# A change to a kernel

A Trainium2 kernel in raw Bass. Each change is traced through the code before it is run; then its result is given, and at the end why.

## The inputs

From the reference program:

~~~python
kernel_name = 'mk_sandwich_d2_jaxref_r8_11ab31'
~~~

The reference program's inputs, by name, type and shape:

~~~text
L0_attn_resid: float32 [1, 1024, 512]
L0_attn_Wq: float32 [512, 512]
L0_attn_Wk: float32 [512, 128]
L0_attn_Wv: float32 [512, 128]
L0_attn_Wo: float32 [512, 512]
L0_ffn_qweight_gu: uint32 [64, 2752]
L0_ffn_qzeros_gu: uint32 [4, 344]
L0_ffn_scales_gu: float32 [4, 2752]
L0_ffn_g_idx_gu: int32 [512]
L0_ffn_qweight_down: uint32 [172, 512]
L0_ffn_qzeros_down: uint32 [10, 64]
L0_ffn_scales_down: float32 [10, 512]
L0_ffn_g_idx_down: int32 [1376]
L1_attn_w_q: float32 [512, 4096]
L1_attn_w_k: float32 [512, 1024]
L1_attn_w_v: float32 [512, 1024]
L1_attn_w_o: float32 [4096, 512]
L1_ffn_W_base: float32 [512, 512]
L1_ffn_b_base: float32 [512]
L1_ffn_W_router: float32 [8, 512]
L1_ffn_lora_A: float32 [8, 16, 512]
L1_ffn_lora_B: float32 [8, 512, 16]
~~~

## The kernel

This version passes the check below. Parts that the changes do not touch are left out, as marked.

~~~python
from contextlib import ExitStack, contextmanager
import concourse.bass as bass
import concourse.mybir as mybir
F32 = mybir.dt.float32
F32R = mybir.dt.float32r
I32 = mybir.dt.int32
U32 = mybir.dt.uint32
ALU = mybir.AluOpType
ACT = mybir.ActivationFunctionType
AX = mybir.AxisListType
P = 128
T = 1024
D = 512
KT = D // P
TB = T // P
HALF = 512
EPS = 1e-5
MASKED = 1e30
HEADS = 32
KV = 8
GH = HEADS // KV
DH0 = D // HEADS
# ... lines 23 to 32 left out
class Core:
    def __init__(self, nc, ctx):
        self.nc, self.own = nc, []
        self.banks = [ctx.enter_context(nc.psum_tensor(f"bank{i}", [P, HALF], F32)) for i in range(4)]
        self.slots = [ctx.enter_context(nc.psum_tensor(f"slot{i}", [P, 2 * HALF], F32)) for i in range(2)]
    def sem(self, name):
        handle = self.nc.alloc_semaphore(name=name)
        self.own.append(handle)
        return handle
    @contextmanager
    def stage(self, name):
        before, self.own = self.own, []
        with ExitStack() as ctx:
            yield lambda n, shape, dt=F32: ctx.enter_context(self.nc.sbuf_tensor(f"{name}_{n}", shape, dt))
# ... lines 47 to 200 stand in the diff
    def __init__(self, core, name, consts, x_src, x_dst, out, ready, tiles, turned_to=None, turn_banks=None, keep=None):
        self.ident, _, self.eps, _ = consts
        self.keep = keep
        self.src = x_src.rearrange("(b p) d -> b p d", p=P)
        self.dst = None if x_dst is None else x_dst.rearrange("(b p) d -> b p d", p=P)
        self.out, self.ready, self.turn_banks, self.turned_to = out, ready, turn_banks, turned_to
        self.x, self.y, self.xn, self.small = tiles
        small = lambda n, i: self.small[:, n * TB * 6 + i * TB:n * TB * 6 + (i + 1) * TB]
        self.stats = [self.small[:, 2 * TB * 6 + i * TB * 6:2 * TB * 6 + (i + 1) * TB * 6].rearrange("p (b s) -> p b s", s=6) for i in range(2)]
        self.mv = [self.small[:, i * TB * 6:i * TB * 6 + 2 * TB].rearrange("p (b s) -> p b s", s=2) for i in range(2)]
        self.std = [small(i, 2) for i in range(2)]
        self.rstd = [small(i, 3) for i in range(2)]
        self.shift = [small(i, 4) for i in range(2)]
        sem = lambda n: core.sem(f"{name}_{n}")
        self.x_loaded = [sem(f"x_loaded{i}") for i in range(self.RING)]
        self.stored = [sem(f"stored{i}") for i in range(self.RING)]
        self.summed = [sem(f"summed{i}") for i in range(2)]
        self.spread = [sem(f"spread{i}") for i in range(2)]
        self.rooted = [sem(f"rooted{i}") for i in range(2)]
        self.inverted = [sem(f"inverted{i}") for i in range(2)]
        self.shifted = [sem(f"shifted{i}") for i in range(2)]
        self.y_ready, self.x_ready, self.xn_ready = sem("y_ready"), sem("x_ready"), sem("xn_ready")
        self.turned, self.hi, self.lo = sem("turned"), sem("hi"), sem("lo")
# ... lines 224 to 227 left out
                sb("xn", [P, 2, D])[:, :, :], sb("small", [P, Seam.SMALL])[:, :])
# ... lines 229 to 243 left out
    def gpsimd(self, pool, b):
# ... lines 245 to 247 left out
        to = self.x[:, r, :] if self.keep is None else self.keep[:, b, :]
        pool.tensor_tensor(to, self.y[:, r, :], self.shift[0][:, b:b + 1].to_broadcast([P, D]),
                           ALU.add).then_inc(self.x_ready, 1)
    def root(self, act, i, b):
        act.wait_ge(self.spread[i], b + 1)
        act.activation(self.std[i][:, b:b + 1], self.mv[i][:, b, 1:2], ACT.Sqrt, bias=self.eps[:, 0:1]).then_inc(self.rooted[i], 1)
    def scalar(self, act, s):
        last = self.turned_to is None
# ... lines 256 to 260 left out
        if 0 <= b < TB:
# ... lines 262 to 264 left out
            act.activation(self.xn[:, b % 2, :], self.y[:, b % self.RING, :], ACT.Identity, scale=self.rstd[1][:, b:b + 1],
                           bias=self.shift[1][:, b:b + 1]).then_inc(self.xn_ready, 1)
# ... lines 267 to 273 left out
    def statistics(self, dve, i, b, x):
        dve.bn_stats(self.stats[i][:, b, :], x).then_inc(self.summed[i], 1)
        dve.wait_ge(self.summed[i], b + 1)
        dve.bn_aggr(self.mv[i][:, b, :], self.stats[i][:, b, :]).then_inc(self.spread[i], 1)
# ... lines 278 to 284 left out
    def vector(self, dve, s):
        last = self.turned_to is None
# ... lines 287 to 293 left out
        if not last and 0 <= b < TB:
            dve.wait_ge(self.hi, b + 1)
            cols = slice(b * P, (b + 1) * P)
            dve.tensor_tensor(self.turned_to[1][:, :, cols], self.turn_banks[b % 2][:, :].rearrange("p (k t) -> p k t", k=KT),
                              self.turned_to[0][:, :, cols].bitcast(F32), ALU.subtract).then_inc(self.lo, 1)
        if s < TB:
            r = s % self.RING
            self.inverse(dve, 0, s)
            dve.wait_ge(self.x_loaded[r], 16 * (s // self.RING + 1))
            if s >= self.RING:
                dve.wait_ge(self.x_ready, s - self.RING + 1)
                if not last:
                    dve.wait_ge(self.xn_ready, s - self.RING + 1)
            dve.wait_ge(self.inverted[0], s + 1)
            dve.scalar_tensor_tensor(self.y[:, r, :], self.out(s), self.rstd[0][:, s:s + 1], self.x[:, r, :],
                                     ALU.mult, ALU.add).then_inc(self.y_ready, 1)
# ... lines 310 to 313 left out
    def tensor(self, pe, b):
        pe.wait_ge(self.xn_ready, b + 1)
# ... lines 316 to 318 left out
            t = pe.transpose(self.turn_banks[b % 2][:, k * P:(k + 1) * P], self.xn[:, b % 2, k * P:(k + 1) * P], self.ident[:, :])
        t.then_inc(self.turned, 1)
def products(pe, out, pairs, start=True, stop=True):
    for n, (w, m) in enumerate(pairs):
        mm = pe.matmul(out, w, m, start=start and n == 0, stop=stop and n == len(pairs) - 1)
# ... lines 324 to 413 stand in the diff
                pool.wait_ge(v_set, 1)
# ... lines 415 to 464 stand in the diff
                     scr[part, g0 * DH0:g1 * DH0, :].rearrange("(g i) t -> i g t", i=DH0)).then_inc(sem, 16)
UNITS0 = [(g, h) for g in range(KV) for h in ((0, 1) if g < KV - 1 else (1, 0))]
RING0, PT0, LEAD0 = 3, 5, 3
def layer0_order():
# ... lines 469 to 471 left out
    done = {}
# ... lines 473 to 475 left out
        done[item] = start + cost + HOP
# ... lines 477 to 485 left out
    while c_todo:
# ... lines 487 to 503 left out
        ready, _, it = min((e for e in able if e[0] <= start + 30), key=lambda e: e[1])
# ... lines 505 to 558 left out
def score_banks():
    home, after, users, at = [], [], [None] * 4, 0
    for g, h in UNITS0:
        for n in range(4 * GH):
# ... lines 563 to 565 left out
            after.append(max((users[b] for b in mine if users[b] is not None), default=None))
            for b in mine:
                users[b] = len(home) - 1
            at = (at + h + 1) % 4
# ... lines 570 to 576 stand in the diff
    DIMS = 3 * DH0
    pe_order, act_order, dve_order, pool_order, ring = layer0_order()
    s_index = {it: n for n, it in enumerate(it for it in dve_order if it[0] == "S")}
    quad = {it[1:]: n for n, it in enumerate(it for it in pe_order if it[0] == "PV")}
# ... lines 581 to 583 left out
    def score_bank(n, c0, c1):
        bank = s_home[n][0]
        return core.slots[bank // 2][:, bank % 2 * HALF + c0:bank % 2 * HALF + c1]
    with core.stage("a0") as sb:
# ... lines 588 to 591 left out
        mm = [sb(f"mm{i}", [P, P]) for i in range(2)]
# ... lines 593 to 608 left out
        with nc.Block() as block:
# ... lines 610 to 634 left out
            def _(pool):
# ... lines 636 to 639 left out
                for it in pool_order:
# ... lines 641 to 647 left out
                    if it[0] == "P":
# ... lines 649 to 653 left out
                        parts = mm[u % 2][:, 0:8 * GH].rearrange("p (s j b) -> p s j b", s=2, b=4)
# ... lines 655 to 670 left out
            def _(act):
                for it in act_order:
# ... lines 673 to 685 left out
                    elif it[0] == "T":
# ... lines 687 to 690 left out
                        act.activation(pt[n % PT][:, j, 0:w], ring_bank(it)[:, 0:w], ACT.Exp, scale=-1.0).then_inc(ring_free, 1)
                    else:
                        if u >= 2:
                            act.wait_ge(norm_done, u - 1)
                        act.activation(ctxt[u % 2][:, :, :, :].rearrange("p b j i -> p (b j i)"), ring_bank(it)[:, :],
                                       ACT.Copy).then_inc(ring_free, 1)
            @block.vector
            def _(dve):
                for it in dve_order:
                    u = it[1]
                    if it[0] == "S":
                        qb, j = it[2], it[3]
                        n, w = s_index[it], (qb + 1) * P
                        if j == 0 and qb == 4 * UNITS0[u][1] and u > LEAD0:
                            dve.wait_ge(m_ready, u - LEAD0)
                        dve.wait_ge(max_full, n + 1)
                        dve.tensor_tensor_reduce(junk[:, s_home[n][0] * HALF:s_home[n][0] * HALF + w], score_bank(n, 0, w), mask[:, T - w:T], 1.0, 3e38,
                                                 ALU.add, ALU.min, low[u % (LEAD0 + 1)][:, j, qb % 4:qb % 4 + 1]).then_inc(max_free, 1)
                    else:
                        dve.wait_ge(ring_free, ring["C", u] + 1)
                        if u >= 2:
                            dve.wait_ge(norm_done, u - 1)
                        dve.reciprocal(rsum[u % 2][:, :, :], ctxt[u % 2][:, :, :, DH0]).then_inc(rec_done, 1)
            @block.tensor
            def _(pe):
                for it in pe_order:
                    u = it[1]
                    g, h = UNITS0[u]
# ... lines 719 to 724 stand in the diff
                            pe.wait_ge(max_free, s_after[n] + 1)
                        for c0 in range(0, w, HALF):
                            c1 = min(c0 + HALF, w)
                            t = pe.matmul(score_bank(n, c0, c1), q_stack[g % QBUFS][:, h, j, qb % 4 * P:(qb % 4 + 1) * P],
# ... lines 729 to 731 left out
                    if it[0] == "PV":
# ... lines 733 to 736 left out
                        pe.wait_ge(ring_free, ring["T", u, kb, GH - 1] + 1)
# ... lines 738 to 762 left out
def attention(core, name, layer, consts, acc, xh, xl, io):
    nc = core.nc
    ident, mask, eps, ones = consts
# ... lines 766 to 826 left out
    with core.stage(name) as sb:
# ... lines 828 to 833 left out
        AJ = 2 if one else 1
        at_h, at_l, wo_h, wo_l = (io[n] for n in ("at_h", "at_l", "wo_h", "wo_l"))
        ahead_loaded = core.sem(f"{name}_ahead_loaded")
# ... lines 837 to 843 left out
            vt = sb("vt", [P, T])
            wkvh, wkvl = sb("wkvh", [P, KT, 2 * P], F32R), sb("wkvl", [P, KT, 2 * P], F32R)
        else:
            DQ = 4 * DH0
            q_stack = sb("q_stack", [DQ, GH, T], F32R)
            k_stack = sb("k_stack", [DQ, KV, T], F32R)
            v_pad = sb("v_pad", [P, TB, GH, P], F32R)
            spread = sb("spread", [P, TB, 2, GH, DH0])
            scale_of = sb("scale_of", [P, 2, HALF])
            scaled = sb("scaled", [P, 2, HALF])
# ... lines 854 to 863 left out
        w_hi = core.sem(f"{name}_w_hi")
# ... lines 865 to 870 left out
        turned = core.sem(f"{name}_turned")
# ... lines 872 to 884 left out
        W_TURN = [w for u in W_AT for w in W_AT[u]]
        W_LAST = [w for w in W_TURN if w[0] == "wo" or w[0] == "q" and w[1] < GH]
        NW = len(W_TURN)
# ... lines 888 to 1338 left out
            "wh": sb("f0_wh", [P, 2, KT, 2, P], F32R), "wl": sb("f0_wl", [P, 2, KT, 2, P], F32R),
            "dh": sb("f0_dh", [P, 2, D], F32R), "dl": sb("f0_dl", [P, 2, D], F32R),
            "shift": sb("f0_shift", [P, 1], U32),
            "raw": sb("f0_raw", [P, 2, 3 * HALF], U32), "nibble": sb("f0_nibble", [P, 2, 3 * HALF], U32)}
# ... lines 1343 to 1350 left out
def finish_layer0(core, consts, xh, xl, ctxn, wo_h, wo_l, x_src, x_dst, tables, io, zeros_scr):
    nc = core.nc
    ident, mask, eps, ones = consts
    GROUPS, TILES = DN_GROUPS, KT + FT
    with core.stage("s1") as sb:
# ... lines 1356 to 1359 left out
        shift, raw, nibble = tables["shift"], tables["raw"], tables["nibble"]
# ... lines 1361 to 1363 left out
        HOT = 80
# ... lines 1365 to 1372 left out
        wh, wl, dh, dl = (tables[n] for n in ("wh", "wl", "dh", "dl"))
# ... lines 1374 to 1385 left out
        selected, diff_done, weight_done, w_hi, w_lo = (core.sem(f"s1_{n}") for n in ("selected", "diff_done", "weight_done", "w_hi", "w_lo"))
# ... lines 1387 to 1605 left out
        shift, raw, nibble = tables["shift"], tables["raw"], tables["nibble"]
        diff = sb("diff", [P, 2, HALF])
        weight = sb("weight", [P, 2, HALF])
        wh, wl, dh, dl = (tables[n] for n in ("wh", "wl", "dh", "dl"))
# ... lines 1610 to 1628 left out
        ahead_loaded = core.sem("f0_ahead_loaded")
# ... lines 1630 to 1642 left out
        def chunk(t, par, c, F):
            if c == 2:
                return t[0:F, par, 2 * HALF:3 * HALF]
            return t[:, par, c * HALF:(c + 1) * HALF].rearrange("p (k s n) -> p k s n", k=2, s=2)[:, :, :, 0:F]
# ... lines 1647 to 1652 left out
            def _(sp):
                def body(f, par, F, F_next):
                    if F_next:
                        sp.wait_ge(S["unpacked"], f + 1)
                        load_nibbles(sp, io, raw, 1 - par, f + 1, F_next, S[f"raw_loaded{1 - par}"])
                sp.sem_inc(S["raw_loaded0"], LOADS)
                turns(sp, body)
                for b in range(way.RING):
                    way.load(sp, b)
                for to, src in ahead:
                    sp.dma_start(to, src).then_inc(ahead_loaded, 16)
                way.sync(sp)
                sp.wait_ge(ahead_loaded, 16 * len(ahead))
# ... lines 1666 to 1718 left out
                act.sem_inc(S["w_hi"], CHUNKS)
# ... lines 1720 to 1836 left out
         "bias": sb("m_bias", [1, D]), "before": sb("m_before", [P, EXPERTS, EXPERTS])}
# ... lines 1838 to 1841 left out
def finish_layer1(core, consts, acc, xh, xl, x_src, out, last, inputs):
    nc = core.nc
    ident, mask, eps, ones = consts
    ER = EXPERTS * RANK
    NH = ER + EXPERTS
    NW = D + NH
    ROUND = TB // 2
    with core.stage("m") as sb:
        w_raw, b_raw, bias, before = (inputs[n] for n in ("w_raw", "b_raw", "bias", "before"))
        at_h, at_l, wo_h, wo_l = (last[n] for n in ("at_h", "at_l", "wo_h", "wo_l"))
        wh, wl = sb("wh", [P, KT, NW], F32R), sb("wl", [P, KT, NW], F32R)
# ... lines 1853 to 1863 left out
        stats, mv = sb("stats", [P, TB, 6]), sb("mv", [P, TB, 2])
        std, rstd, shift = sb("std", [P, TB]), sb("rstd", [P, TB]), sb("shift", [P, TB])
        w_done, w_added, bias_zero = core.sem("m_w_done"), core.sem("m_w_added"), core.sem("m_bias_zero")
        w_hi, w_lo = core.sem("m_w_hi"), core.sem("m_w_lo")
# ... lines 1868 to 1870 left out
        out_done, summed, spread, rooted = (core.sem(f"m_{n}") for n in ("out_done", "summed", "spread", "rooted"))
        inverted, shifted, normed, o_ready = (core.sem(f"m_{n}") for n in ("inverted", "shifted", "normed", "o_ready"))
        stored = [core.sem(f"m_stored{i}") for i in range(4)]
# ... lines 1874 to 1879 left out
        dst = out.rearrange("(b p) d -> b p d", p=P)
# ... lines 1881 to 1884 left out
        with nc.Block() as block:
            @block.sync
            def _(sp):
                for b in range(TB):
                    way.load(sp, b)
                for b in range(TB):
                    sp.wait_ge(o_ready, b + 1)
                    sp.dma_start(dst[b], o[:, b % 4, :]).then_inc(stored[b % 4], 16)
                for i in range(4):
                    sp.wait_ge(stored[i], 32)
# ... lines 1895 to 1947 left out
                def root(b):
                    act.wait_ge(spread, b + 1)
                    act.activation(std[:, b:b + 1], mv[:, b, 1:2], ACT.Sqrt, bias=eps[:, 0:1]).then_inc(rooted, 1)
# ... lines 1951 to 2021 left out
                def statistics(b):
                    dve.wait_ge(out_done, b + 1)
                    dve.bn_stats(stats[:, b, :], out_bank(b)).then_inc(summed, 1)
                    dve.wait_ge(summed, b + 1)
                    dve.bn_aggr(mv[:, b, :], stats[:, b, :]).then_inc(spread, 1)
# ... lines 2027 to 2061 left out
            def _(pe):
# ... lines 2063 to 2075 left out
                def base(b):
# ... lines 2077 to 2095 left out
                def project(b):
                    if b >= 4:
                        pe.wait_ge(w_added, b - 3)
                    toks = slice(b * P, (b + 1) * P)
# ... lines 2100 to 2131 left out
def program(nc, io, out):
    with ExitStack() as ctx, ExitStack() as ctx_w:
        core = Core(nc, ctx)
        sb = lambda n, shape, dt=F32: ctx.enter_context(nc.sbuf_tensor(n, shape, dt))
        ident, mask, eps, ones = sb("ident", [P, P]), sb("mask", [P, T]), sb("eps", [P, 1]), sb("ones", [P, P])
        consts = (ident, mask, eps, ones)
        acc = sb("acc", [P, TB, D])
        x_scr = [nc.dram_tensor(f"x_after_{i}", (T, D), F32).ap() for i in range(2)]
# ... lines 2140 to 2158 stand in the diff
            fed = {"qgu": io["L0_ffn_qweight_gu"], "qdn": io["L0_ffn_qweight_down"], "qzeros_gu": io["L0_ffn_qzeros_gu"],
                   "qzeros_dn": io["L0_ffn_qzeros_down"], "scales_gu": io["L0_ffn_scales_gu"], "scales_dn": io["L0_ffn_scales_down"],
                   "idx_gu": io["L0_ffn_g_idx_gu"], "idx_dn": io["L0_ffn_g_idx_down"], "group": io["group"], "shift": io["shift"]}
            finish_layer0(core, consts, xh, xl, acc, wo_h, wo_l, resid, x_scr[0], tables, fed, zeros_scr)
            ctx_w.close()
            wq_raw = right(nc.sbuf_tensor("wq_raw", [P, 2, KT, P], F32, side="right"))
            wkv_raw = right(nc.sbuf_tensor("wkv_raw", [P, KT, 2 * P], F32, side="right"))
            ahead = [(wkv_raw[:, :, i * P:(i + 1) * P], io[f"L1_attn_w_{w}"].rearrange("(k p) n -> p k n", p=P)[:, :, 0:P])
# ... lines 2167 to 2170 left out
        last = {"at_h": sb("at_h", [P, 2, T], F32R), "at_l": sb("at_l", [P, 2, T], F32R),
                "wo_h": sb("wo_h1", [P, 2, D], F32R), "wo_l": sb("wo_l1", [P, 2, D], F32R)}
        inputs, loads = mixture_inputs(sb, io)
# ... lines 2174 to 2178 left out
def shape_constants():
# ... lines 2180 to 2185 left out
    scaled = np.where(freq < f32(lo / context), freq / f32(factor), freq)
    smooth = np.clip((f32(context) * freq - f32(lo)) / f32(hi - lo), f32(0), f32(1))
    mixed = (f32(1) - smooth) * (freq / f32(factor)) + smooth * freq
    mid = (freq >= f32(lo / context)) & (freq <= f32(hi / context))
    freq = np.where(mid, mixed, scaled).astype(f32)
# ... lines 2191 to 2198 stand in the diff
        "group": np.ascontiguousarray(np.broadcast_to(np.arange(DN_GROUPS, dtype=f32), (P, DN_GROUPS))),
        "before": np.ascontiguousarray(np.broadcast_to(np.tril(np.ones((EXPERTS, EXPERTS), f32), -1), (P, EXPERTS, EXPERTS))),
    }
_LAID_OUT = ["L1_ffn_W_base", "L1_ffn_W_router", "L1_ffn_lora_A", "L1_ffn_lora_B"]
# ... lines 2203 to 2212 left out
def kernel(**inputs):
# ... lines 2214 to 2223 left out
    io = {name: nc.dram_tensor(f"in_{name}", a.shape, mybir.dt.from_np(a.dtype), kind="ExternalInput").ap()
# ... lines 2225 to 2229 left out
~~~

## The check

Each version is built for the chip and then run in the instruction-level simulator with its race detector on. The run must end, and the outputs must be finite and agree with the reference within bounds. A version can fail by a data race, a semaphore race, a deadlock, NaN or inf, wrong values, a read of memory that it has not written, or a refusal by the build. The simulator fills memory that was never written with NaN and refuses most reads of bytes that still belong to an earlier tile. The race detector takes semaphore waits and drains, with what follows from them, as order. Queue order serves between TensorE's matmuls and transposes, except in the row-tile case below; on another engine it does not order a compute instruction's write after an earlier compute instruction's read, whatever the distance. It also counts as data races, when nothing orders them, two engines on one PSUM bank and 32-partition quadrant, reads included; two matmuls from different row tiles of one tiling mode into one bank and quadrant; and two Pool instructions in which different Q7 cores both read or both write the same 16 partitions, the cores being counted from each operand's start partition. A wait on an engine's compute instruction covers its earlier compute instructions. Most reads of SBUF or PSUM bytes last written under another tensor's name are refused, padding included.

## Change 1, to the kernel above

~~~diff
--- before.py
+++ after.py
@@ -47,154 +47,6 @@
             self.nc.clear_and_free_semaphores(self.own)
             self.nc.all_engine_barrier()
         self.own = before
-def constants(core, tensors, ident_d, mask_d):
-    nc = core.nc
-    ident, mask, eps, ones = tensors
-    loaded = core.sem("const_loaded")
-    set_ = core.sem("const_set")
-    with nc.Block() as block:
-        @block.sync
-        def _(sp):
-            sp.dma_start(ident[:, :], ident_d).then_inc(loaded, 16)
-            sp.dma_start(mask[:, :], mask_d).then_inc(loaded, 16)
-            sp.wait_ge(loaded, 32)
-        @block.vector
-        def _(dve):
-            dve.memset(eps[:, :], EPS).then_inc(set_, 1)
-            dve.memset(ones[:, :], 1.0).then_inc(set_, 1)
-            dve.wait_ge(set_, 2)
-def seam(core, name, consts, acc, xh, xl, x_src, x_dst, residual, last, ahead=(), on_pool=None):
-    nc = core.nc
-    ident, mask, eps, ones = consts
-    src = x_src.rearrange("(b p) d -> p b d", p=P)
-    dst = x_dst.rearrange("(b p) d -> p b d", p=P) if x_dst is not None else None
-    with core.stage(name) as sb:
-        x_in = sb("x_in", [P, TB, D]) if residual else acc
-        xn = sb("xn", [P, TB, D])
-        stats = [sb(f"stats{i}", [P, TB, 6]) for i in range(2)]
-        mv = [sb(f"mv{i}", [P, TB, 2]) for i in range(2)]
-        std = [sb(f"std{i}", [P, TB]) for i in range(2)]
-        rstd = [sb(f"rstd{i}", [P, TB]) for i in range(2)]
-        shift = sb("shift", [P, TB])
-        x_loaded = [core.sem(f"{name}_x_loaded{h}") for h in range(2)]
-        stored = core.sem(f"{name}_stored")
-        ahead_loaded = core.sem(f"{name}_ahead_loaded")
-        stat = core.sem(f"{name}_stat")
-        std_ready = core.sem(f"{name}_std_ready")
-        scaled = core.sem(f"{name}_scaled")
-        x_new = core.sem(f"{name}_x_new")
-        x_new_dve = core.sem(f"{name}_x_new_dve")
-        shifted = core.sem(f"{name}_shifted")
-        xn_ready = core.sem(f"{name}_xn_ready")
-        pool_step = core.sem(f"{name}_pool_step")
-        turned = core.sem(f"{name}_turned")
-        hi_ready = core.sem(f"{name}_hi_ready")
-        lo_ready = core.sem(f"{name}_lo_ready")
-        hb = TB // 2
-        with nc.Block() as block:
-            @block.sync
-            def _(sp):
-                for h in range(2):
-                    sp.dma_start(x_in[:, h * hb:(h + 1) * hb, :], src[:, h * hb:(h + 1) * hb, :]).then_inc(x_loaded[h], 16)
-                for to, src_ in ahead:
-                    sp.dma_start(to, src_).then_inc(ahead_loaded, 16)
-                if dst is not None:
-                    for h in range(2):
-                        if last and h:
-                            sp.wait_ge(x_new_dve, hb)
-                        else:
-                            sp.wait_ge(x_new, (h + 1) * hb)
-                        sp.dma_start(dst[:, h * hb:(h + 1) * hb, :], acc[:, h * hb:(h + 1) * hb, :]).then_inc(stored, 16)
-                    sp.wait_ge(stored, 32)
-                if ahead:
-                    sp.wait_ge(ahead_loaded, 16 * len(ahead))
-            @block.gpsimd
-            def _(pool):
-                for b in range(hb if last else TB) if residual else ():
-                    pool.wait_ge(x_loaded[b // hb], 16)
-                    pool.wait_ge(scaled, b + 1)
-                    pool.tensor_tensor(acc[:, b, :], acc[:, b, :], x_in[:, b, :], ALU.add).then_inc(x_new, 1)
-                if on_pool is not None:
-                    on_pool(pool, ahead_loaded, pool_step)
-            @block.scalar
-            def _(act):
-                for n in range((2 if residual else 0) + (0 if last else 2)):
-                    i, h = (n // 2 if residual else 1), n % 2
-                    act.wait_ge(stat, n * (2 * hb + 1) + 2 * hb)
-                    act.activation(std[i][:, h * hb:(h + 1) * hb], mv[i][:, h * hb:(h + 1) * hb, 1], ACT.Sqrt,
-                                   bias=eps[:, 0:1]).then_inc(std_ready, 1)
-                    if i:
-                        act.wait_ge(shifted, h + 1)
-                        for b in range(h * hb, (h + 1) * hb):
-                            act.activation(xn[:, b, :], acc[:, b, :], ACT.Identity, scale=rstd[1][:, b:b + 1],
-                                           bias=shift[:, b:b + 1]).then_inc(xn_ready, 1)
-                if not last:
-                    for n in range(2 * KT):
-                        act.wait_ge(turned, n + 1)
-                        k, h = n % KT, n // KT
-                        act.activation(xh[:, k, h * HALF:(h + 1) * HALF], core.banks[n % 4][:, :],
-                                       ACT.Copy).then_inc(hi_ready, 1)
-            @block.vector
-            def _(dve):
-                count = [0]
-                def statistics(i, h, ready):
-                    blocks = range(h * hb, (h + 1) * hb)
-                    for b in blocks:
-                        ready(b)
-                        dve.bn_stats(stats[i][:, b, :], acc[:, b, :]).then_inc(stat, 1)
-                    for n, b in enumerate(blocks):
-                        dve.wait_ge(stat, count[0] + n + 1)
-                        dve.bn_aggr(mv[i][:, b, :], stats[i][:, b, :]).then_inc(stat, 1)
-                    count[0] += 2 * hb
-                def root(i, h, n):
-                    dve.wait_ge(std_ready, n)
-                    dve.reciprocal(rstd[i][:, h * hb:(h + 1) * hb], std[i][:, h * hb:(h + 1) * hb]).then_inc(stat, 1)
-                    count[0] += 1
-                    dve.wait_ge(stat, count[0])
-                done = 0
-                if residual:
-                    for h in range(2):
-                        statistics(0, h, lambda b: None)
-                        done += 1
-                        root(0, h, done)
-                        for b in range(h * hb, (h + 1) * hb):
-                            dve.tensor_scalar(acc[:, b, :], acc[:, b, :], mv[0][:, b, 0:1], rstd[0][:, b:b + 1],
-                                              ALU.subtract, ALU.mult).then_inc(scaled, 1)
-                else:
-                    for h in range(2):
-                        dve.wait_ge(x_loaded[h], 16)
-                if last:
-                    dve.wait_ge(x_loaded[1], 16)
-                    for b in range(hb, TB):
-                        dve.wait_ge(scaled, b + 1)
-                        dve.tensor_tensor(acc[:, b, :], acc[:, b, :], x_in[:, b, :], ALU.add).then_inc(x_new_dve, 1)
-                    return
-                for h in range(2):
-                    statistics(1, h, (lambda b: dve.wait_ge(x_new, b + 1)) if residual else (lambda b: None))
-                    done += 1
-                    root(1, h, done)
-                    half = slice(h * hb, (h + 1) * hb)
-                    dve.scalar_tensor_tensor(shift[:, half], mv[1][:, half, 0], -1.0, rstd[1][:, half],
-                                             ALU.mult, ALU.mult).then_inc(shifted, 1)
-                for n in range(2 * KT):
-                    dve.wait_ge(hi_ready, n + 1)
-                    k, h = n % KT, n // KT
-                    cols = slice(h * HALF, (h + 1) * HALF)
-                    dve.tensor_tensor(xl[:, k, cols], core.banks[n % 4][:, :], xh[:, k, cols].bitcast(F32),
-                                      ALU.subtract).then_inc(lo_ready, 1)
-            @block.tensor
-            def _(pe):
-                if last:
-                    return
-                for n in range(2 * KT):
-                    k, h = n % KT, n // KT
-                    if n >= 4:
-                        pe.wait_ge(lo_ready, n - 3)
-                    for b in range(hb):
-                        pe.wait_ge(xn_ready, h * hb + b + 1)
-                        t = pe.transpose(core.banks[n % 4][:, b * P:(b + 1) * P], xn[:, h * hb + b, k * P:(k + 1) * P],
-                                         ident[:, :])
-                    t.then_inc(turned, 1)
 class Seam:
     RING = 4
     STEPS = TB + 3
@@ -324,90 +176,74 @@
     return mm
 def three(wh, wl, mh, ml):
     return [(wh, mh), (wh, ml), (wl, mh)]
-class Layer0Weights:
-    NW = 2 * D + 3 * P
-    SW = D + 2 * P
-    def __init__(self, raw, cos, sin, io):
-        self.raw, self.cos, self.sin = raw, cos, sin
-        cols = (("Wq", 0, D), ("Wk", D, D + P), ("Wv", D + P, self.SW))
-        self.loads = [(raw[:, :, a:b], io[f"L0_attn_{w}"].rearrange("(k p) n -> p k n", p=P)) for w, a, b in cols]
-        self.loads += [(cos[:, :], io["cos"]), (sin[:, :], io["sin"])]
-    def swap(self, pool, loaded, step):
-        view = lambda a, b: self.raw[:, :, a:b].rearrange("p k (h s i) -> p k h s i", s=2, i=DH0 // 2)
-        pool.wait_ge(loaded, 16 * len(self.loads))
-        for a, b, o in ((0, D, self.SW), (D, D + P, self.SW + D)):
-            for s in range(2):
-                pool.tensor_copy(view(o, o + b - a)[:, :, :, s, :], view(a, b)[:, :, :, 1 - s, :]).then_inc(step, 1)
-        pool.wait_ge(step, 4)
-def project_layer0(core, consts, xh, xl, weights, q_scr, k_scr, v32, k_stack, q_first):
+def project_layer0(core, consts, x, x_src, io, q_scr, k_scr, v32, k_stack, q_first, stacked):
     nc = core.nc
     ident, mask, eps, ones = consts
-    raw, cos, sin, NW, SW = weights.raw, weights.cos, weights.sin, weights.NW, weights.SW
-    QK = D // P + 1
+    QK, NW = D + P, D + 2 * P
+    STEPS = range(-3, TB + 2)
+    inside = lambda b: 0 <= b < TB
+    xn_bank = lambda b: core.banks[b % 2]
     with core.stage("p0") as sb:
+        raw = sb("raw", [P, KT, NW])
         wh = sb("wh", [P, KT, NW], F32R)
         wl = sb("wl", [P, KT, NW], F32R)
-        direct = sb("direct", [P, 2, HALF])
-        vt = direct[:, :, :].rearrange("p h t -> p (h t)")
-        swapped = sb("swapped", [P, 2, HALF])
-        rot = sb("rot", [P, 2, HALF])
-        rh = sb("rh", [P, 2, HALF], F32R)
-        rl = sb("rl", [P, 2, HALF], F32R)
-        w_hi = core.sem("p0_w_hi")
-        w_split = core.sem("p0_w_split")
-        vt_done, vt_copied = core.sem("p0_vt_done"), core.sem("p0_vt_copied")
-        proj = core.sem("p0_proj")
-        prod = core.sem("p0_prod")
-        rotated = core.sem("p0_rotated")
-        rh_ready, rl_ready = core.sem("p0_rh_ready"), core.sem("p0_rl_ready")
+        turn = sb("turn", [P, TB, 2, DH0])
+        stats = sb("stats", [P, TB, 6])
+        mv = sb("mv", [P, TB, 2])
+        std, rstd, shift = sb("std", [P, TB]), sb("rstd", [P, TB]), sb("shift", [P, TB])
+        xn = sb("xn", [P, 2, D])
+        xh = sb("xh", [P, 2, KT, P], F32R)
+        xl = sb("xl", [P, 2, KT, P], F32R)
+        direct = sb("direct", [P, 2, QK])
+        swapped = sb("swapped", [P, 2, QK])
+        rot = sb("rot", [P, 2, QK])
+        rh = sb("rh", [P, 2, QK], F32R)
+        rl = sb("rl", [P, 2, QK], F32R)
+        ident_loaded, turn_loaded, mask_loaded = core.sem("p0_ident_loaded"), core.sem("p0_turn_loaded"), core.sem("p0_mask_loaded")
+        x_loaded = [core.sem(f"p0_x_loaded{b}") for b in range(TB)]
+        w_loaded = [core.sem(f"p0_w_loaded{k}") for k in range(KT)]
+        w_hi, w_split = core.sem("p0_w_hi"), core.sem("p0_w_split")
+        const_set = core.sem("p0_const_set")
+        summed, spread, rooted = core.sem("p0_summed"), core.sem("p0_spread"), core.sem("p0_rooted")
+        inverted, shifted, xn_ready = core.sem("p0_inverted"), core.sem("p0_shifted"), core.sem("p0_xn_ready")
+        xn_turned, x_hi, x_lo = core.sem("p0_xn_turned"), core.sem("p0_x_hi"), core.sem("p0_x_lo")
+        projected, multiplied, rotated = core.sem("p0_projected"), core.sem("p0_multiplied"), core.sem("p0_rotated")
+        v_set, v_kept = core.sem("p0_v_set"), core.sem("p0_v_kept")
+        rot_turned, rot_hi, rot_lo = core.sem("p0_rot_turned"), core.sem("p0_rot_hi"), core.sem("p0_rot_lo")
         sent = [core.sem(f"p0_sent{i}") for i in range(2)]
-        v_proj, v_set, v_hi = core.sem("p0_v_proj"), core.sem("p0_v_set"), core.sem("p0_v_hi")
-        filled, stacked = core.sem("p0_filled"), core.sem("p0_stacked")
-        CH = 2 * QK
-        chunk = lambda n: ((n // 2 + QK - 1) % QK, n % 2)
-        W_PIECES = ((D + P, SW), (0, D + P), (SW, NW))
+        filled = core.sem("p0_filled")
+        parts = ((0, D, -DH0 ** -0.5, 2), (D, QK, 1.0, 3))
         with nc.Block() as block:
             @block.sync
             def _(sp):
-                for n in range(CH):
-                    m, h = chunk(n)
-                    sp.wait_ge(rl_ready, n + 1)
+                src = x_src.rearrange("(b p) d -> b p d", p=P)
+                load_x = lambda b: sp.dma_start(x[:, b, :], src[b]).then_inc(x_loaded[b], 16)
+                for b in range(3):
+                    load_x(b)
+                sp.dma_start(ident[:, :], io["ident"]).then_inc(ident_loaded, 16)
+                for k in range(KT):
+                    for w, c0, c1 in (("Wq", 0, D), ("Wk", D, QK), ("Wv", QK, NW)):
+                        sp.dma_start(raw[:, k, c0:c1], io[f"L0_attn_{w}"][k * P:(k + 1) * P, :]).then_inc(w_loaded[k], 16)
+                sp.dma_start(turn[:, :, :, :].rearrange("p b s i -> p (b s i)"), io["turn"]).then_inc(turn_loaded, 16)
+                for b in range(3, TB):
+                    load_x(b)
+                sp.dma_start(mask[:, :], io["mask"]).then_inc(mask_loaded, 16)
+                for b in range(TB):
+                    i, toks = b % 2, slice(b * P, (b + 1) * P)
+                    sp.wait_ge(rot_lo, 2 * (b + 1))
                     for part, r in ((0, rh), (1, rl)):
-                        out = (q_scr[part, m * P:(m + 1) * P, h * HALF:(h + 1) * HALF] if m < QK - 1
-                               else k_scr[part, :, h * HALF:(h + 1) * HALF])
-                        sp.dma_start(out, r[:, n % 2, :].bitcast(F32)).then_inc(sent[n % 2], 16)
-                    if n == 1:
-                        for i in range(2):
-                            sp.wait_ge(sent[i], 32)
-                        sp.wait_ge(filled, 2)
-                        load_stack(sp, k_stack, k_scr, 0, KV, (0, 0, 1), stacked)
-                    if n == 3:
-                        for i in range(2):
-                            sp.wait_ge(sent[i], 64)
-                        for i in range(2):
-                            load_stack(sp, q_first[:, i, :, :], q_scr[:, :, i * HALF:(i + 1) * HALF], 0, GH, (0, 1, 0), stacked)
-                for i in range(2):
-                    sp.wait_ge(sent[i], 32 * (CH // 2))
-                sp.wait_ge(stacked, 16 * 9)
-            @block.scalar
-            def _(act):
-                for a, b in W_PIECES:
-                    act.activation(wh[:, :, a:b], raw[:, :, a:b], ACT.Copy).then_inc(w_hi, 1)
-                for h in range(2):
-                    act.wait_ge(vt_done, h + 1)
-                    act.activation(vt[:, h * HALF:(h + 1) * HALF], core.banks[2 + h][:, :], ACT.Copy).then_inc(vt_copied, 1)
-                for n in range(CH):
-                    act.wait_ge(rotated, n + 1)
-                    if n >= 2:
-                        act.wait_ge(sent[n % 2], 32 * (n // 2))
-                    act.activation(rh[:, n % 2, :], rot[:, n % 2, :], ACT.Copy,
-                                   scale=(-DH0 ** -0.5 if chunk(n)[0] < QK - 1 else 1.0)).then_inc(rh_ready, 1)
-                act.wait_ge(v_proj, 1)
-                act.wait_ge(v_set, 2)
-                for b in range(2):
-                    act.activation(v32[:, 4 * b:4 * b + 4, :, 0:DH0], core.banks[b][:, :].rearrange("p (b g i) -> p b g i", b=4, i=DH0),
-                                   ACT.Copy).then_inc(v_hi, 1)
-                act.wait_ge(v_hi, 2)
+                        sp.dma_start(k_scr[part, :, toks], r[:, i, D:QK].bitcast(F32)).then_inc(sent[i], 16)
+                        sp.dma_start(q_scr[part, :, toks].rearrange("(m p) t -> p m t", p=P),
+                                     r[:, i, 0:D].bitcast(F32).rearrange("p (m t) -> p m t", t=P)).then_inc(sent[i], 16)
+                    if b % 4 == 3:
+                        half, toks = b // 4, slice(b // 4 * HALF, (b // 4 + 1) * HALF)
+                        for j in range(2):
+                            sp.wait_ge(sent[j], 128 * (half + 1))
+                        if half == 0:
+                            sp.wait_ge(filled, 2)
+                        load_stack(sp, k_stack[:, :, toks], k_scr[:, :, toks], 0, KV, (0, 0, 1), stacked[half])
+                        load_stack(sp, q_first[:, half, :, :], q_scr[:, :, toks], 0, GH, (0, 1, 0), stacked[half])
+                sp.wait_ge(mask_loaded, 16)
             @block.gpsimd
             def _(pool):
                 pool.memset(v32[:, :, :, :], 0.0).then_inc(v_set, 1)
@@ -415,50 +251,135 @@
                 pool.memset(v32[:, :, :, DH0:DH0 + 1], 1.0).then_inc(v_set, 1)
                 pool.memset(k_stack[:, :, :].bitcast(F32), -1.0).then_inc(filled, 1)
                 pool.memset(q_first[:, :, :, :].bitcast(F32), 0.0).then_inc(filled, 1)
+                for b in range(TB):
+                    pool.wait_ge(multiplied, 3 * (b + 1))
+                    if b >= 2:
+                        pool.wait_ge(rot_turned, b - 1)
+                    pool.tensor_tensor(rot[:, b % 2, :], direct[:, b % 2, :], swapped[:, b % 2, :], ALU.add).then_inc(rotated, 1)
+            @block.scalar
+            def _(act):
+                act.wait_ge(const_set, 2)
+                for s in STEPS:
+                    b = s + 3
+                    if inside(b):
+                        act.wait_ge(spread, b + 1)
+                        act.activation(std[:, b:b + 1], mv[:, b, 1:2], ACT.Sqrt, bias=eps[:, 0:1]).then_inc(rooted, 1)
+                    b = s + 1
+                    if inside(b):
+                        act.wait_ge(xn_turned, b + 1)
+                        if b >= 2:
+                            act.wait_ge(projected, b - 1)
+                        act.activation(xh[:, b % 2, :, :], xn_bank(b)[:, :].rearrange("p (k t) -> p k t", k=KT), ACT.Copy).then_inc(x_hi, 1)
+                    if s == -2:
+                        for k in range(KT):
+                            act.wait_ge(w_loaded[k], 48)
+                            act.activation(wh[:, k, :], raw[:, k, :], ACT.Copy).then_inc(w_hi, 1)
+                    b = s - 2
+                    if inside(b):
+                        act.wait_ge(rot_turned, b + 1)
+                        if b >= 2:
+                            act.wait_ge(sent[b % 2], 64 * (b // 2))
+                        for c0, c1, scale, bank in parts:
+                            act.activation(rh[:, b % 2, c0:c1], core.banks[bank][:, 0:c1 - c0], ACT.Copy, scale=scale).then_inc(rot_hi, 1)
+                    b = s + 2
+                    if inside(b):
+                        act.wait_ge(shifted, b + 1)
+                        if b >= 2:
+                            act.wait_ge(xn_turned, b - 1)
+                        act.activation(xn[:, b % 2, :], x[:, b, :], ACT.Identity, scale=rstd[:, b:b + 1],
+                                       bias=shift[:, b:b + 1]).then_inc(xn_ready, 1)
+                    b = s
+                    if inside(b):
+                        if b == 0:
+                            act.wait_ge(v_set, 2)
+                        act.wait_ge(projected, b + 1)
+                        act.activation(v32[:, b, :, 0:DH0], core.slots[b % 2][:, QK:NW].rearrange("p (g i) -> p g i", i=DH0),
+                                       ACT.Copy).then_inc(v_kept, 1)
             @block.vector
             def _(dve):
-                for n, (a, b) in enumerate(W_PIECES):
-                    dve.wait_ge(w_hi, n + 1)
-                    dve.tensor_tensor(wl[:, :, a:b], raw[:, :, a:b], wh[:, :, a:b].bitcast(F32),
-                                      ALU.subtract).then_inc(w_split, 1)
-                for n in range(CH):
-                    m, h = chunk(n)
-                    cols = slice(h * HALF, (h + 1) * HALF)
-                    scale = -DH0 ** -0.5 if m < QK - 1 else 1.0
-                    dve.wait_ge(proj, n + 1)
-                    dve.tensor_tensor(direct[:, n % 2, :], core.slots[n % 2][:, 0:HALF], cos[:, cols],
-                                      ALU.mult).then_inc(prod, 1)
-                    dve.tensor_tensor(swapped[:, n % 2, :], core.slots[n % 2][:, HALF:2 * HALF], sin[:, cols],
-                                      ALU.mult).then_inc(prod, 1)
-                    dve.wait_ge(prod, 2 * n + 2)
-                    dve.tensor_tensor(rot[:, n % 2, :], direct[:, n % 2, :], swapped[:, n % 2, :],
-                                      ALU.add).then_inc(rotated, 1)
-                    dve.wait_ge(rh_ready, n + 1)
-                    dve.scalar_tensor_tensor(rl[:, n % 2, :], rot[:, n % 2, :], scale, rh[:, n % 2, :].bitcast(F32),
-                                             ALU.mult, ALU.subtract).then_inc(rl_ready, 1)
+                dve.memset(eps[:, :], EPS).then_inc(const_set, 1)
+                dve.memset(ones[:, :], 1.0).then_inc(const_set, 1)
+                for s in STEPS:
+                    b = s + 3
+                    if inside(b):
+                        dve.wait_ge(x_loaded[b], 16)
+                        dve.bn_stats(stats[:, b, :], x[:, b, :]).then_inc(summed, 1)
+                    b = s + 1
+                    if inside(b):
+                        dve.wait_ge(x_hi, b + 1)
+                        dve.tensor_tensor(xl[:, b % 2, :, :], xn_bank(b)[:, :].rearrange("p (k t) -> p k t", k=KT),
+                                          xh[:, b % 2, :, :].bitcast(F32), ALU.subtract).then_inc(x_lo, 1)
+                    b = s + 3
+                    if inside(b):
+                        dve.wait_ge(summed, b + 1)
+                        dve.bn_aggr(mv[:, b, :], stats[:, b, :]).then_inc(spread, 1)
+                    if s == -2:
+                        for k in range(KT):
+                            dve.wait_ge(w_hi, k + 1)
+                            dve.tensor_tensor(wl[:, k, :], raw[:, k, :], wh[:, k, :].bitcast(F32), ALU.subtract).then_inc(w_split, 1)
+                    b = s - 2
+                    if inside(b):
+                        if b >= 2:
+                            dve.wait_ge(sent[b % 2], 64 * (b // 2))
+                        for i, (c0, c1, scale, bank) in enumerate(parts):
+                            dve.wait_ge(rot_hi, 2 * b + i + 1)
+                            dve.scalar_tensor_tensor(rl[:, b % 2, c0:c1], core.banks[bank][:, 0:c1 - c0], scale,
+                                                     rh[:, b % 2, c0:c1].bitcast(F32), ALU.mult, ALU.subtract).then_inc(rot_lo, 1)
+                    b = s + 3
+                    if inside(b):
+                        dve.wait_ge(rooted, b + 1)
+                        dve.reciprocal(rstd[:, b:b + 1], std[:, b:b + 1]).then_inc(inverted, 1)
+                        dve.wait_ge(inverted, b + 1)
+                        dve.scalar_tensor_tensor(shift[:, b:b + 1], mv[:, b, 0:1], -1.0, rstd[:, b:b + 1],
+                                                 ALU.mult, ALU.mult).then_inc(shifted, 1)
+                    b = s
+                    if inside(b):
+                        if b == 0:
+                            dve.wait_ge(turn_loaded, 16)
+                        dve.wait_ge(projected, b + 1)
+                        if b >= 2:
+                            dve.wait_ge(rotated, b - 1)
+                        view = lambda t: t.rearrange("p (h s i) -> p h s i", s=2, i=DH0 // 2)
+                        qk = core.slots[b % 2][:, 0:QK]
+                        dve.tensor_tensor(direct[:, b % 2, :].rearrange("p (h i) -> p h i", i=DH0), qk.rearrange("p (h i) -> p h i", i=DH0),
+                                          turn[:, b, 0, :].unsqueeze(1).to_broadcast([P, QK // DH0, DH0]), ALU.mult).then_inc(multiplied, 1)
+                        for h in range(2):
+                            dve.tensor_tensor(view(swapped[:, b % 2, :])[:, :, h, :], view(qk)[:, :, 1 - h, :],
+                                              turn[:, b, 1, h * DH0 // 2:(h + 1) * DH0 // 2].unsqueeze(1)
+                                              .to_broadcast([P, QK // DH0, DH0 // 2]), ALU.mult).then_inc(multiplied, 1)
             @block.tensor
             def _(pe):
-                pe.wait_ge(w_split, 1)
-                for h in range(2):
-                    cols, vc = slice(h * HALF, (h + 1) * HALF), slice(D + P, SW)
-                    products(pe, core.banks[2 + h][:, :], [pr for k in range(KT) for pr in three(
-                        wh[:, k, vc], wl[:, k, vc], xh[:, k, cols], xl[:, k, cols])]).then_inc(vt_done, 1)
-                pe.wait_ge(vt_copied, 2)
-                for b in range(TB):
-                    mm = pe.transpose(core.banks[b // 4][:, (b % 4) * P:(b % 4 + 1) * P], vt[:, b * P:(b + 1) * P], ident[:, :])
-                mm.then_inc(v_proj, 1)
-                pe.wait_ge(w_split, 3)
-                for n in range(CH):
-                    m, h = chunk(n)
-                    cols = slice(h * HALF, (h + 1) * HALF)
-                    if n >= 2:
-                        pe.wait_ge(prod, 2 * (n - 1))
-                    for s, base in ((0, 0), (1, SW)):
-                        wc = slice(base + m * P, base + (m + 1) * P)
-                        pairs = [pr for k in range(KT)
-                                 for pr in three(wh[:, k, wc], wl[:, k, wc], xh[:, k, cols], xl[:, k, cols])]
-                        mm = products(pe, core.slots[n % 2][:, s * HALF:(s + 1) * HALF], pairs)
-                    mm.then_inc(proj, 1)
+                pe.wait_ge(ident_loaded, 16)
+                for s in STEPS:
+                    b = s + 1
+                    if inside(b):
+                        pe.wait_ge(xn_ready, b + 1)
+                        if b >= 2:
+                            pe.wait_ge(x_lo, b - 1)
+                        for k in range(KT):
+                            t = pe.transpose(xn_bank(b)[:, k * P:(k + 1) * P], xn[:, b % 2, k * P:(k + 1) * P], ident[:, :])
+                        t.then_inc(xn_turned, 1)
+                    b = s
+                    if inside(b):
+                        pe.wait_ge(x_lo, b + 1)
+                        if b >= 2:
+                            pe.wait_ge(multiplied, 3 * (b - 1))
+                            pe.wait_ge(v_kept, b - 1)
+                        if b == 0:
+                            pe.wait_ge(w_split, KT)
+                        for c0, c1 in ((0, D), (D, NW)):
+                            mm = products(pe, core.slots[b % 2][:, c0:c1], [pr for k in range(KT) for pr in three(
+                                xh[:, b % 2, k, :], xl[:, b % 2, k, :], wh[:, k, c0:c1], wl[:, k, c0:c1])])
+                        mm.then_inc(projected, 1)
+                    b = s - 1
+                    if inside(b):
+                        pe.wait_ge(rotated, b + 1)
+                        if b:
+                            pe.wait_ge(rot_lo, 2 * b)
+                        for c0, c1, _, bank in parts:
+                            for c in range(c0, c1, P):
+                                t = pe.transpose(core.banks[bank][:, c - c0:c - c0 + P], rot[:, b % 2, c:c + P], ident[:, :])
+                        t.then_inc(rot_turned, 1)
 def load_stack(sp, stack, scr, g0, g1, parts, sem):
     for n, part in enumerate(parts):
         sp.dma_start(stack[n * DH0:(n + 1) * DH0, :, :].bitcast(F32),
@@ -570,7 +491,7 @@
     return home, after
 def width0(h, kb):
     return HALF - P * (kb % 4) if kb // 4 == h else HALF
-def attention0(core, consts, v32, k_stack, q_first, q_scr, wo, wo_h, wo_l, ctxn):
+def attention0(core, consts, v32, k_stack, q_first, stacked, q_scr, wo, wo_h, wo_l, ctxn):
     nc = core.nc
     ident, mask, eps, ones = consts
     UNITS, RING, PT, QBUFS = 2 * KV, RING0, PT0, 3
@@ -719,6 +640,8 @@
                     if it[0] == "S":
                         qb, j = it[2], it[3]
                         n, w = s_index[it], (qb + 1) * P
+                        if u < 2 and qb == 4 * h and j == 0:
+                            pe.wait_ge(stacked[h], 16 * 6)
                         if g and g != UNITS0[u - 1][0] and qb == 4 * h and j == 0:
                             pe.wait_ge(q_loaded[g % QBUFS], (96 if g % QBUFS else 0) + 112 * (g // QBUFS))
                         if s_after[n] is not None:
@@ -2140,19 +2063,14 @@
         q_scr = nc.dram_tensor("q_parts", (2, D, T), F32).ap()
         k_scr = nc.dram_tensor("k_parts", (2, P, T), F32).ap()
         zeros_scr = nc.dram_tensor("zeros", (ZERO_ROWS, INTER // 4), F32).ap()
-        constants(core, consts, io["ident"], io["mask"])
         resid = io["L0_attn_resid"].rearrange("b t d -> (b t) d")
         with nc.sbuf_tensor("v32", [P, TB, KV, 2 * DH0], F32) as v32, nc.sbuf_tensor("k_stack", [P, KV, T], F32R) as k_stack, \
                 nc.sbuf_tensor("q_first", [P, 2, GH, HALF], F32R) as q_first:
-            with nc.sbuf_tensor("xh0", [P, KT, T], F32R) as xh, nc.sbuf_tensor("xl0", [P, KT, T], F32R) as xl:
-                with nc.sbuf_tensor("w0", [P, KT, Layer0Weights.NW], F32) as raw, nc.sbuf_tensor("cos", [P, T], F32) as cos, \
-                        nc.sbuf_tensor("sin", [P, T], F32) as sin:
-                    weights = Layer0Weights(raw, cos, sin, io)
-                    seam(core, "s0", consts, acc, xh, xl, resid, None, False, False, weights.loads, weights.swap)
-                    project_layer0(core, consts, xh, xl, weights, q_scr, k_scr, v32, k_stack, q_first)
+            stacked = [core.sem(f"stacked{i}") for i in range(2)]
+            project_layer0(core, consts, acc, resid, io, q_scr, k_scr, v32, k_stack, q_first, stacked)
             right = ctx_w.enter_context
             wo_h, wo_l = (right(nc.sbuf_tensor(n, [P, KT, D], F32R, side="right")) for n in ("wo_h", "wo_l"))
-            attention0(core, consts, v32, k_stack, q_first, q_scr, io["L0_attn_Wo"], wo_h, wo_l, acc)
+            attention0(core, consts, v32, k_stack, q_first, stacked, q_scr, io["L0_attn_Wo"], wo_h, wo_l, acc)
         xh, xl = sb("xh", [P, KT, T], F32R), sb("xl", [P, KT, T], F32R)
         with ExitStack() as ctx_f:
             tables = swiglu_tables(lambda n, shape, dt=F32: ctx_f.enter_context(nc.sbuf_tensor(n, shape, dt)))
@@ -2191,8 +2109,8 @@
     phase = (f32(2.0 * math.pi) * np.arange(T).astype(f32)[:, None] * freq[None, :]).astype(f32)
     cos, sin = np.cos(phase).T, np.sin(phase).T
     return {
-        "cos": np.ascontiguousarray(np.tile(np.concatenate([cos, cos]), (P // DH0, 1)), dtype=f32),
-        "sin": np.ascontiguousarray(np.tile(np.concatenate([-sin, sin]), (P // DH0, 1)), dtype=f32),
+        "turn": np.ascontiguousarray(np.stack([np.concatenate([cos, cos]).T, np.concatenate([-sin, sin]).T], axis=1)
+                                     .reshape(TB, P, 4 * DH0 // 2).transpose(1, 0, 2).reshape(P, TB * 2 * DH0), dtype=f32),
         "ident": np.eye(P, dtype=f32),
         "mask": np.concatenate([np.zeros((P, T - P), f32), np.triu(np.full((P, P), MASKED, f32), 1)], axis=1),
         "shift": (4 * (np.arange(P) % NIBBLES)).astype(np.uint32)[:, None],
~~~

### Trace

1. Hunks in order.
 - Hunk 1 removes `constants` and `seam`, with their semaphores, waits and buffers.
 - Hunk 2 removes `Layer0Weights` and rewrites `project_layer0`. New SBUF: `raw`, `wh`, `wl`, `turn`, `stats`, `mv`, `std`, `rstd`, `shift`, `xn`, `xh`, `xl`, `direct`, `swapped`, `rot`, `rh`, `rl`. PSUM: `banks[0..1]` for turned xn, `banks[2..3]` for turned rot, `slots[0..1]` for products. About 25 new semaphores. Steps run over `range(-3, TB + 2)`.
 - Hunk 3 rewrites the bodies of pool, scalar, vector and tensor.
 - Hunk 4 gives `attention0` the argument `stacked`.
 - Hunk 5 adds `pe.wait_ge(stacked[h], 16 * 6)` before the first scores of units 0 and 1.
 - Hunk 6 drops the old calls in `program` and allocates two `stacked` semaphores.
 - Hunk 7 replaces `cos`/`sin` by `turn`, [P, TB*2*DH0].

2. Space. Outer bytes per partition: ident 512, mask 4096, ones 512, acc 16384, v32 8192, k_stack 32768, q_first 16384, about 79 KB. Stage: three weight tensors at 12288 give 36864, turn 1024, small ones 352, xn/xh/xl 12288, five pair buffers at 5120 give 25600, together 76128. The total, about 155 KB, is far under the roughly 208 KiB usable. Closed.

3. Products. `QK` = 640 and `NW` = 768. The ranges (0, 512) and (512, 768) each lie in one bank of a 1024-column slot. The stationary is `xh[:, b % 2, k, :]`, 128 columns, and the moving operand is at most 512. `three(xh, xl, wh, wl)` gives xh·wh, xh·wl, xl·wh. The output has tokens on partitions, which fits the later q/k/v column views. Closed.

4. `turn`. Host: the stack is (T, 2, 16), reshaped to (8, 128, 4*16//2 = 32), transposed to (128, 8, 32), flattened to 256 = TB*2*DH0. `"p b s i -> p (b s i)"` matches it. The factors of the half swap also match: output half h takes input half 1-h and factor `turn[:, b, 1, h*8:(h+1)*8]`. Closed.

5. First writers of the constants. `eps` and `ones` are set by DVE, and ACT waits `const_set` for 2 before the first Sqrt. `ident` is loaded before PE's `ident_loaded` wait. `mask` is waited on by sp at the block's end. Closed.

6. Could the step loops of ACT and DVE block each other? Order within one step s, up to the point of interest:
 - ACT: (a) b=s+3: `act.wait_ge(spread, b + 1)`, Sqrt, inc `rooted`; (b) b=s+1: `act.wait_ge(xn_turned, b + 1)`, copy to `xh`, inc `x_hi`; then weights, rot, xn, v.
 - DVE: (a) b=s+3: `bn_stats`; (b) b=s+1: `dve.wait_ge(x_hi, b + 1)`, write `xl`; (c) b=s+3: `bn_aggr`, inc `spread`; then weights, rot, reciprocal and shift, rotary.

 Trip s=-3: ACT waits spread ≥ 1. DVE does bn_stats 0, skips (b) because b=-2, and bn_aggr 0 makes spread 1. ACT roots, rooted becomes 1, and DVE inverts and shifts. ACT's b=s+2=-1 is outside. The trip completes.

 Trip s=-2: ACT waits spread ≥ 2. DVE does bn_stats 1, (b) has b=-1 and is skipped, and bn_aggr 1 makes spread 2. ACT roots, then waits `w_loaded` and copies four weight pieces; DVE subtracts them and finishes reciprocal and shift for 1. ACT's b=s+2=0 waits shifted ≥ 1, writes `xn` slot 0, and xn_ready becomes 1. The trip completes.

 Trip s=-1: ACT (a) has b=2 and waits spread ≥ 3. DVE does bn_stats 2, then (b) has b=0, which is inside, so it waits x_hi ≥ 1. `x_hi` is incremented only by ACT (b), whose first increment belongs to b=0, in this same trip after ACT (a). The third increment of `spread` is DVE (c) with b=2, in this same trip after DVE (b).

7. Could anything else supply either count? `spread` stands at 2 and only `bn_aggr` raises it. `x_hi` stands at 0 and only the xh copy raises it. PE is not the obstacle: at s=-1 it sees xn_ready = 1, transposes block 0 into `banks[0]`, makes xn_turned 1, and at s=0 waits x_lo ≥ 1, which DVE has not given. Each engine's instruction stream passes its waits in order, so ACT cannot reach the copy and DVE cannot reach `bn_aggr`. The cycle is: ACT waits on spread 3, behind DVE's wait on x_hi 1, behind ACT's wait on spread 3. It holds on every schedule.

8. Remaining places: reads of `core.slots[b % 2]`. ACT reads columns 640:768 after `projected` ≥ b+1. DVE reads columns 0:640 after the same wait, and columns 512:640 lie in the same 2 KiB bank. DVE never waits `v_kept`, and ACT's v copy waits on no `multiplied` of that block. DVE's waits in step s, on x_hi, rot_hi and rooted, all name ACT instructions ahead of the v copy. The Trainium skill's PSUM page counts two reading engines on one bank and quadrant as a collision. This is a second fault, but its first trip is s=0, after the stop in trip -1.

9. The xn and rot banks: DVE waits `x_hi` or `rot_hi` before reading what ACT has read, and PE waits `x_lo` or `rot_lo` before rewriting. Both are ordered.

10. `sent`: per block two parts with two DMAs of 16 each give 64. After four blocks each of the two semaphores holds 128, matching `128 * (half + 1)`. `stacked[half]` gets three DMAs from each of two calls, 96 = 16*6. These counts close.

11. Weighing. No operand or space fault shows, and nothing unordered is seen in trips -3 and -2. The first fault met is the ACT/DVE wait cycle in trip s=-1, certain on any schedule. The unordered ACT and DVE reads of a slot's second bank would come only in trip 0. The forecast is a deadlock.

Verdict before the run: it deadlocks (chance of passing: 2 in 100).

### Result

The version deadlocked.

~~~text
DeadlockException: Deadlock detected!
simulate(): machine quiescent with 29 timeline(s) still parked — deadlock:
  core 0 I-141: parked on SemWait { wait: SyncWait { sync_type: semaphore, id: 130, ant_name: Some("p0_multiplied"), wait_mode: sem_ge_imm, wait_value: Some(3), wait_reg: None }, receive_overhead_ns: 35 }
  core 0 I-180: parked on SemWait { wait: SyncWait { sync_type: semaphore, id: 121, ant_name: Some("p0_spread"), wait_mode: sem_ge_imm, wait_value: Some(3), wait_reg: None }, receive_overhead_ns: 8 }
  core 0 I-311: parked on SemWait { wait: SyncWait { sync_type: semaphore, id: 127, ant_name: Some("p0_x_hi"), wait_mode: sem_ge_imm, wait_value: Some(1), wait_reg: None }, receive_overhead_ns: 7 }
[cut]
~~~

## Trying a fix

Steps 6 and 7 found it: I-180 is ACT at `p0_spread` 3, I-311 DVE at `p0_x_hi` 1; `p0_multiplied` 3 is Pool downstream. The rest is cut. `bn_aggr` must precede DVE's `x_hi` wait. Step 8's bank overlap also needs ACT to wait on `multiplied`.

~~~diff
--- before.py
+++ after.py
@@ -294,4 +294,5 @@
                             act.wait_ge(v_set, 2)
                         act.wait_ge(projected, b + 1)
+                        act.wait_ge(multiplied, 3 * (b + 1))
                         act.activation(v32[:, b, :, 0:DH0], core.slots[b % 2][:, QK:NW].rearrange("p (g i) -> p g i", i=DH0),
                                        ACT.Copy).then_inc(v_kept, 1)
@@ -305,4 +306,6 @@
                         dve.wait_ge(x_loaded[b], 16)
                         dve.bn_stats(stats[:, b, :], x[:, b, :]).then_inc(summed, 1)
+                        dve.wait_ge(summed, b + 1)
+                        dve.bn_aggr(mv[:, b, :], stats[:, b, :]).then_inc(spread, 1)
                     b = s + 1
                     if inside(b):
@@ -310,8 +313,4 @@
                         dve.tensor_tensor(xl[:, b % 2, :, :], xn_bank(b)[:, :].rearrange("p (k t) -> p k t", k=KT),
                                           xh[:, b % 2, :, :].bitcast(F32), ALU.subtract).then_inc(x_lo, 1)
-                    b = s + 3
-                    if inside(b):
-                        dve.wait_ge(summed, b + 1)
-                        dve.bn_aggr(mv[:, b, :], stats[:, b, :]).then_inc(spread, 1)
                     if s == -2:
                         for k in range(KT):
~~~

In trip -1 `spread` now reaches 3 before DVE waits on `x_hi`, so ACT can root and copy. The new ACT wait counts three DVE products per block; DVE reaches them in trip s needing only ACT work ahead of the v copy, so no new cycle forms. PE already waits on both readers before rewriting a slot. No space changes. The remaining risk is a fault hidden behind the deadlock, such as the `stacked` loads that cross the stage end. Chance of passing: 80 in 100.

The patched version passed the check.

The run confirms that the reordered `bn_aggr` ends the deadlock and that the patched version passes, though it was not run on a chip. The patch cures the wait cycle. The added ACT wait on `multiplied` gives up the overlap of the v copy with DVE's products of that block, and moving `bn_aggr` gives up the `xl` subtract between it and `bn_stats`. No run tested the two parts alone, so no run shows that the ACT wait is needed. Its need rests on the code, where nothing else orders the two reads of the slot's second bank, and on the check's rule, which counts two engines on one PSUM bank and quadrant as a data race, reads included.

## Why change 1 failed

The deciding rule is in the code: an engine passes its waits in program order, so an increment behind a wait cannot serve what that wait depends on. The debugging page of the Trainium skill lists an unsatisfiable set of semaphore waits as a cause of hangs, so a chip would hang too.

Before the change, `seam` protected these lines: ACT and DVE finished the statistics and roots of both halves before either began the split of the turned blocks. The v copies were safe as well, since ACT read `core.banks` while DVE read `core.slots`.

The trace in hindsight. The forecast was right, and steps 6 and 7 decided it. One false number stands in step 1, "About 25 new semaphores". The stage allocates 38 handles, eight of them `x_loaded` and four `w_loaded`, and `program` adds two `stacked`. Step 7 also names the wrong wait for PE: in trip s=0 its first wait is `pe.wait_ge(xn_ready, b + 1)` with b=1, for 2, which stuck ACT has not given, so PE stops there and never reaches the `x_lo` wait. The cycle is unaffected.

Step 8's second fault was not reached in the failing run, because the stop came first. The patched version does not have it: ACT's `act.wait_ge(multiplied, 3 * (b + 1))` puts the v copy after DVE's three reads of that slot.

To carry over. When two engines run a software-pipelined loop over several blocks per trip, write each engine's waits and increments in order for the first trip in which two stages are both active, and look for a wait on each side placed ahead of the increment that the other needs.
